# A change to a kernel

A Trainium2 kernel in raw Bass for eight cores. Each change is traced through the code before it is run; then its result is given, and at the end why.

## The inputs

From the reference program:

~~~python
kernel_name = 'mk_seq_postln_d1_jaxref_1024_c6b7c8'
~~~

The reference program's inputs, by name, type and shape, before any split over the cores:

~~~text
L0_attn_x: float32 [8, 2048, 1024]
L0_attn_Wq: float32 [1024, 1024]
L0_attn_bq: float32 [1024]
L0_attn_Wk: float32 [1024, 1024]
L0_attn_bk: float32 [1024]
L0_attn_Wv: float32 [1024, 1024]
L0_attn_bv: float32 [1024]
L0_attn_Wo: float32 [1024, 1024]
L0_attn_bo: float32 [1024]
L0_attn_Wrf: float32 [1, 16, 64, 64]
L0_ffn_base_W: float32 [1024, 1024]
L0_ffn_base_b: float32 [1024]
L0_ffn_disc_mu: float32 [8, 1024]
L0_ffn_disc_sigma: float32 [8, 1024]
L0_ffn_down_W: float32 [8, 1024, 64]
L0_ffn_down_b: float32 [8, 64]
L0_ffn_up_W: float32 [8, 64, 1024]
L0_ffn_up_b: float32 [8, 1024]
L0_ffn_conv_W: float32 [8, 1024, 1024]
L0_ffn_conv_b: float32 [8, 1024]
~~~

## The kernel

This version passes the check below. Parts that the changes do not touch are left out, as marked.

~~~python
from contextlib import ExitStack
import numpy as np
import concourse.bass as bass
import concourse.mybir as mybir
from concourse.bass_utils import run_bass_kernel_spmd
F32 = mybir.dt.float32
BF16 = mybir.dt.bfloat16
AF = mybir.ActivationFunctionType
ALU = mybir.AluOpType
AX = mybir.AxisListType
NCORES = 8
L = 2048
D = 1024
C = 8
LT = 16
E = 8
EPS_ATTN = 1e-6
EPS_LN = 1e-5
W3_H = 0
W3_MSEL = 2048
W3_WD = 3072
W3_WU = 3584
W3_CB = 4104
W3_BB = 3072
Y_MSTAT = 3072
Y_MCOLS = 3312
Y_LTERM = 3328
Y_DISC = 3456
Y_MTMP = 3648
S_EX = 1
S_T = 2
S_DEN = 3
S_LN = 4
S_WO = 7
S_ADD = 8
S_RS = 9
S_AP = 10
S_X2T = 11
NSTEP = S_X2T + 31
NST = 6
HELD = (6, 7, 8)
LAST = [6, 7, 8, 0, 9, 1, 10, 2, 11, 3, 12, 13, 4, 14, 15, 5]
PART = (3, 7, 11, 14, 15)
BSTEP = [33, 34, 35, 36, 37, 38, 39, 40]
def build_program():
    nc = bass.Bass("TRN2", target_bir_lowering=False)
    def din(name, shape, dt=F32):
        return nc.dram_tensor(name, shape, dt, kind="ExternalInput").ap()
# ... lines 49 to 69 left out
    out = nc.dram_tensor("out", [L, D], F32, kind="ExternalOutput").ap()
    out_t = out.rearrange("(t p) d -> t p d", p=128)
    with ExitStack() as ctx:
        def sb(name, shape, dt=BF16):
            return ctx.enter_context(nc.sbuf_tensor(name, shape, dt))
        def pst(name):
            return ctx.enter_context(nc.psum_tensor(name, [128, 512], F32))
        xt = sb("xt", [128, 16384])
        xr = sb("xr", [128, 16384])
        ekr = sb("ekr", [128, 16384])
        w1 = sb("w1", [128, 8192])
        w2 = sb("w2", [128, 8192])
        w3 = sb("w3", [128, 8192])
        w4 = sb("w4", [128, 8192])
        yt = sb("yt", [128, 8192])
        gt = sb("gt", [128, 8192])
        kring = sb("kring", [128, 3072])
        nring = sb("nring", [128, 1024])
# ... lines 88 to 95 left out
        dcol = sb("dcol", [128, 24], F32)
        dbf = sb("dbf", [128, 16])
        dprow = sb("dprow", [1, 128])
# ... lines 99 to 118 left out
        bias = ekr.bitcast(F32)[:, 4352:5376]
        bqw = gt[:, 4096:6144].rearrange("p (k c m) -> p k c m", k=2, c=C)
        pb = [pst(f"pb{i}") for i in range(8)]
        pbb = [p.bitcast(BF16) for p in pb]
        def sem(name):
            return ctx.enter_context(nc.semaphore(name))
# ... lines 125 to 144 left out
        y_mm = sem("y_mm")
# ... lines 146 to 148 left out
        n_mm = sem("n_mm")
        g_mm = sem("g_mm")
# ... lines 151 to 164 left out
        y_ev = sem("y_ev")
        g_eva = sem("g_eva")
# ... lines 167 to 177 left out
        v_eps = sem("v_eps")
        v_nz = sem("v_nz")
        k2_sq = sem("k2_sq")
        acc_r = sem("acc_r")
# ... lines 182 to 184 left out
        dblk_ev = sem("dblk_ev")
        nt_ev = sem("nt_ev")
        g_evv = sem("g_evv")
        v_disc = sem("v_disc")
        b_col = sem("b_col")
        a_ev = sem("a_ev")
        b_ev = sem("b_ev")
        mx_rd = sem("mx_rd")
        sub_ad = sem("sub_ad")
# ... lines 194 to 210 left out
        nmb = sem("nmb")
        phn = sem("phn")
        g_hone = sem("g_hone")
        def kt(i):
            return kring[:, (i % 3) * 512:(i % 3) * 512 + 512]
        def k2(i):
            return kring[:, 1536 + (i % 3) * 512:2048 + (i % 3) * 512]
        def lnd(i):
            return kring.bitcast(F32)[:, (i % 2) * 512:(i % 2) * 512 + 512]
        def rd(i):
            return kring[:, 2048 + (i % 2) * 512:2560 + (i % 2) * 512]
        def phi(i):
            return ekr[:, (i % 8) * 512:(i % 8) * 512 + 512]
        def eqr(i):
            return ekr[:, 4096 + (i % 3) * 512:4608 + (i % 3) * 512]
        def subr(i):
            return ekr.bitcast(F32)[:, 2816 + (i % 3) * 512:3328 + (i % 3) * 512]
        def mxn(i):
            return mx[:, (i % 3) * 8:(i % 3) * 8 + 8]
        def dblk(c):
            return nring[:, c * 128:c * 128 + 128]
        def w0(c):
            return w0pb[:, c * 128:c * 128 + 128]
        def x2t(lt, kc):
            b = (lt // 4) * 4096 + kc * 512 + (lt % 4) * 128
            return xt[:, b:b + 128]
        G_EVA = [2, 3, 5, 6, 8, 9, 11, 12]
        G_EVV = [0, 1, 1, 2, 2, 3, 3, 4]
        def x2t_wait(e, lt):
            e.wait_ge(d_x2[lt % 2], 16 * (lt // 2 + 1))
            if lt >= 1:
                e.wait_ge(d_x2[(lt - 1) % 2], 16 * ((lt - 1) // 2 + 1))
        def ek4(i):
            ltb, c = divmod(i, 8)
            e = ekr[:, ltb * 4096:ltb * 4096 + 4096].rearrange("p (j f) -> p j f", j=4)
            return e[:, :, c * 128:c * 128 + 128]
        def lns(lt):
            return lnst[:, (lt % 4) * 20:(lt % 4) * 20 + 20]
        blk = ctx.enter_context(nc.Block())
        @blk.tensor
        def _(t):
            for i in range(33):
                if i < 32:
# ... lines 254 to 260 left out
                    for kc in range(C):
                        if i == 0 and kc % 2 == 0:
                            t.wait_ge(d_x0[kc // 2], 16)
                        mm = t.matmul(pb[i % 2][:, 0:512],
                                      w1[:, c * 1024 + kc * 128:c * 1024 + kc * 128 + 128],
                                      xt[:, ltb * 4096 + kc * 512:ltb * 4096 + kc * 512 + 512],
                                      start=(kc == 0), stop=(kc == C - 1))
                    mm.then_inc(k_mm, 1)
                if i >= 1:
                    n = i - 1
# ... lines 271 to 275 left out
                    for j in range(4):
                        o = pb[2 + n % 2][:, j * 128:j * 128 + 128]
                        t.matmul(o, kt(n)[:, j * 128:j * 128 + 128], w0(n % 8), start=True,
                                 stop=False)
                        mm = t.matmul(o, k2(n)[:, j * 128:j * 128 + 128], negmask_s[:],
                                      start=False, stop=True)
                    mm.then_inc(ek_mm, 1)
            t.wait_ge(ek_ex, 32)
            for g in range(16):
                half, kc = divmod(g, 8)
                if g >= 4:
                    t.wait_ge(y_ev, g - 3)
                for lt in range(LT):
                    if g == 0 and lt % 4 == 0:
                        t.wait_ge(d_xr[lt // 4], 16)
                    mm = t.matmul(pb[g % 4][:, 0:512],
                                  xr[:, lt * 1024 + kc * 128:lt * 1024 + kc * 128 + 128],
                                  ekr[:, lt * 1024 + half * 512:lt * 1024 + half * 512 + 512],
                                  start=(lt == 0), stop=(lt == LT - 1))
                mm.then_inc(y_mm, 1)
                if g == 1:
                    t.wait_ge(acc_a, 24)
                    t.wait_ge(d_const, 80)
                    for c in range(C):
                        mm = t.matmul(pb[4][:, c:c + 1], acc[:, c * 128:c * 128 + 128],
                                      onesf_s[:, 0:1], start=True, stop=True)
                    mm.then_inc(dcol_mm, 1)
                if g == 3:
                    t.wait_ge(d_ch, 1)
                    t.matmul(pb[5][:, 0:8], blk1_s[:], dcol[:, 0:8], start=True,
                             stop=True).then_inc(z_mm, 1)
                if g == 5:
                    t.wait_ge(d_ch, 5)
                    t.wait_ge(d_ident, 16)
                    for c in range(C):
                        t.matmul(pb[6 + c // 4][0:1, (c % 4) * 128:(c % 4) * 128 + 128],
                                 dbf[:, c:c + 1], identb_s[:], start=True, stop=True)
                    t.matmul(pb[4][0:1, 128:256], dbf[:, 8:9], identb_s[:], start=True,
                             stop=True).then_inc(drow_mm, 1)
                if g >= 8:
                    for i in (2 * g - 16, 2 * g - 15):
# ... lines 317 to 320 left out
                        if i >= 2:
                            t.wait_ge(a_ev, i - 1)
                        for j in range(4):
                            wb = (qh * 4 + j) * 1024 + qk * 128
                            mm = t.matmul(pb[6 + i % 2][:, j * 128:j * 128 + 128],
                                          w2[:, wb:wb + 128], w0(qh * 4 + j), start=True,
                                          stop=True)
                        mm.then_inc(a_mm, 1)
            t.wait_ge(b_col, 2)
            for c in range(C):
                o = pb[4 + c // 4][:, (c % 4) * 128:(c % 4) * 128 + 128]
                t.matmul(o, bqw[:, 0, c, :], w0(c), start=True, stop=False)
                mm = t.matmul(o, bqw[:, 1, c, :], w0(c), start=False, stop=True)
            mm.then_inc(b_mm, 1)
            t.wait_ge(d_wv, 16)
            t.wait_ge(d_wo, 16)
            t.wait_ge(d_rows, 16)
            t.wait_ge(drow_ev, 1)
            t.wait_ge(y_ev, 16)
            for s in range(C + 2):
                if s < C:
                    nb = pb[(0, 1, 6)[s % 3]]
                    if s == 2:
                        t.wait_ge(a_ev, 15)
                    if s >= 3:
                        t.wait_ge(nt_ev, s - 2)
                    for kc in range(C):
                        b = kc * 1024 + s * 128
                        t.matmul(nb[:, 0:128], w3[:, b:b + 128], yt[:, b:b + 128],
                                 start=(kc == 0), stop=False)
                    t.matmul(nb[:, 0:128], kring[0:1, s * 128:s * 128 + 128],
                             kring[0:1, 2048 + s * 128:2176 + s * 128],
                             start=False, stop=True).then_inc(n_mm, 1)
                if s >= 2:
                    c = s - 2
                    t.wait_ge(nt_ev, c + 1)
                    if c == 1:
                        t.wait_ge(b_ev, 1)
                    if c >= 2:
                        t.wait_ge(g_eva, G_EVA[c - 2])
                        if c % 2 == 1:
                            t.wait_ge(g_evv, G_EVV[c - 2])
                    for half in range(2):
                        o = pb[2 + 2 * (c % 2) + half][:, 0:512]
                        mm = t.matmul(o, nring[:, c * 128:c * 128 + 128],
                                      w4[:, c * 1024 + half * 512:c * 1024 + half * 512 + 512],
                                      start=True, stop=(c > 0))
                        if c == 0:
                            mm = t.matmul(o, dprow[:],
                                          kring[0:1, 1024 + half * 512:1536 + half * 512],
                                          start=False, stop=True)
                        mm.then_inc(g_mm, 1)
            def base(lt, oh, bank, alone):
                for kc in range(C):
                    wb = kc * 1024 + oh * 512
                    mm = t.matmul(bank[:, 0:512], x2t(lt, kc), w2[:, wb:wb + 512],
                                  start=(kc == 0), stop=(alone and kc == C - 1))
                return mm
            def base_aside(lt, oh, bank):
                x2t_wait(t, lt)
                base(lt, oh, bank, True).then_inc(base_mm, 1)
            for g in range(NSTEP):
                n = g
                if n < 32:
                    lt, half = divmod(n, 2)
                    if n == 0:
                        t.wait_ge(a_ev, 16)
                        t.wait_ge(nt_ev, 8)
                    if n >= 2:
                        t.wait_ge(s_ad, n - 1)
                    for kc in range(C):
                        wb = kc * 1024 + half * 512
                        mm = t.matmul(pb[n % 2][:, 0:512], x2t(lt, kc), w1[:, wb:wb + 512],
                                      start=(kc == 0), stop=(kc == C - 1))
                    mm.then_inc(s_mm, 1)
                n = g - S_WO
                if 0 <= n < 32:
                    lt, half = divmod(n, 2)
                    t.wait_ge(phn, 2 * lt + 2)
                    if n == 0:
                        t.wait_ge(g_eva, 12)
                        t.wait_ge(g_evv, 4)
                    if n >= 2:
                        t.wait_ge(res_ad, n - 1)
                    for c in range(C):
                        mm = t.matmul(pb[5 + half][:, 0:512],
                                      phi(2 * lt + c // 4)[:, (c % 4) * 128:(c % 4) * 128 + 128],
                                      gt[:, c * 1024 + half * 512:c * 1024 + half * 512 + 512],
                                      start=(c == 0), stop=(c == C - 1))
                    mm.then_inc(wo_mm, 1)
                if g in BSTEP:
                    i = BSTEP.index(g)
                    if i == 0:
                        t.wait_ge(d_wbase, 16)
                        t.wait_ge(s_ad, 32)
                    if i >= 2:
                        t.wait_ge(st_ad, i - 1)
                    base_aside(i // 2, i % 2, pb[i % 2])
                n = g - S_DEN
                if 0 <= n < 32:
                    if n == 0:
                        t.wait_ge(dblk_ev, 1)
                    t.wait_ge(d_t[n % 3], 16 * (n // 3 + 1))
                    if n >= 1:
                        t.wait_ge(den_ln, n)
                    for j in range(4):
                        mm = t.matmul(pb[4][:, j * 128:j * 128 + 128], dblk((n % 2) * 4 + j),
                                      phi(n)[:, j * 128:j * 128 + 128], start=True, stop=True)
                    mm.then_inc(den_mm, 1)
                if g == NSTEP - 1:
                    base_aside(4, 0, pb[2])
            def held(i, oh):
                base(HELD[i], oh, pb[2 * i + oh], False)
            base_aside(4, 1, pb[3])
            t.wait_ge(den_ln, 32)
            base_aside(5, 0, pb[4])
            t.wait_ge(res_ad, 32)
            base_aside(5, 1, pb[5])
            t.wait_ge(st_ad, 8)
            held(0, 0)
            t.wait_ge(l_ch, 4)
            t.matmul(pb[6][:, 0:8], onesf_s[:], lsum[:, 0:8], start=True,
                     stop=True).then_inc(loss_mm, 1)
            held(0, 1)
            t.wait_ge(st_ad, 10)
# ... lines 446 to 450 left out
            for ltb in range(4):
                if ltb >= 2:
                    t.wait_ge(h_ev, ltb - 1)
                for kc in range(C):
                    mm = t.matmul(pb[6 + ltb % 2][0:64, 0:512],
                                  w3[:, W3_WD + kc * 64:W3_WD + kc * 64 + 64],
                                  xt[:, ltb * 4096 + kc * 512:ltb * 4096 + kc * 512 + 512],
                                  start=(kc == 0), stop=(kc == C - 1))
                mm.then_inc(h_mm, 1)
            t.wait_ge(st_ad, 12)
            held(2, 0)
# ... lines 462 to 464 left out
            for kc in range(C):
                if kc % 2 == 0:
                    t.wait_ge(d_wct[kc // 2], 16)
                for oh in range(2):
                    mm = t.matmul(pb[6 + oh][0:65, 0:512],
                                  w3[:, W3_WU + kc * 65:W3_WU + kc * 65 + 65],
                                  wc[:, kc * 1024 + oh * 512:kc * 1024 + oh * 512 + 512],
                                  start=(kc == 0), stop=(kc == C - 1))
            mm.then_inc(m_mm, 1)
            for i, lt in enumerate(LAST):
                if i >= 4:
                    t.wait_ge(o_ap, i - 3)
                for oh in range(2):
                    bank = pb[2 * (i % 4) + oh]
                    if lt >= NST:
                        if lt not in HELD:
                            base(lt, oh, bank, False)
                        t.matmul(bank[:, 0:512], identb_s[:],
                                 xr[:, lt * 1024 + oh * 512:lt * 1024 + oh * 512 + 512],
                                 start=False, stop=False)
                    if i == 0 and oh == 0:
                        t.wait_ge(m_ev, 1)
                        t.wait_ge(mb_ad, 1)
                        t.wait_ge(g_hone, 1)
                    mm = t.matmul(bank[:, 0:512], w3[0:65, W3_H + lt * 128:W3_H + lt * 128 + 128],
                                  w3[0:65, W3_MSEL + oh * 512:W3_MSEL + oh * 512 + 512],
                                  start=(lt < NST), stop=True)
                mm.then_inc(out_mm, 1)
        @blk.scalar
        def _(a):
            a.preload_act_table_set("natural_log_exp_and_others")
            a.wait_ge(d_const, 80)
            for i in range(33):
                if i < 32:
                    a.wait_ge(k_mm, i + 1)
                    if i >= 3:
                        a.wait_ge(ek_mm, i - 2)
                    a.activation(kt(i), pb[i % 2][:, 0:512], AF.Identity,
                                 bias=smallsb[:, 8 + i % 8:9 + i % 8], scale=1.0).then_inc(k_ev, 1)
                if i >= 1:
                    n = i - 1
                    a.wait_ge(ek_mm, n + 1)
                    a.activation(ek4(n), pb[2 + n % 2][:].rearrange("p (j f) -> p j f", j=4),
                                 AF.Exp, bias=0.0, scale=1.0).then_inc(ek_ex, 1)
            for g in range(16):
                half, kc = divmod(g, 8)
                a.wait_ge(y_mm, g + 1)
                a.activation(yt[:, kc * 1024 + half * 512:kc * 1024 + half * 512 + 512],
                             pb[g % 4][:, 0:512], AF.Identity, bias=0.0,
                             scale=1.0).then_inc(y_ev, 1)
            a.wait_ge(b_mm, 1)
            for half in range(2):
                x = a.activation(bias[:, half * 512:half * 512 + 512], pb[4 + half][:, 0:512],
                                 AF.Identity, bias=0.0, scale=1.0)
            x.then_inc(b_ev, 1)
            for c in range(C):
                for half in range(2 - c % 2):
                    a.wait_ge(g_mm, 2 * c + half + 1)
                    a.activation(gt[:, c * 1024 + half * 512:c * 1024 + half * 512 + 512],
                                 pb[2 + 2 * (c % 2) + half][:, 0:512], AF.Identity, bias=0.0,
                                 scale=1.0).then_inc(g_eva, 1)
            a.wait_ge(v_eps, 1)
            for g in range(NSTEP):
                n = g - S_LN
                if 0 <= n < 32:
                    a.wait_ge(den_mm, n + 1)
                    a.activation(lnd(n), pb[4][:, 0:512], AF.Ln, bias=0.0,
                                 scale=1.0).then_inc(den_ln, 1)
                    a.wait_ge(den_ln, n + 1)
                    if n >= 2:
                        a.wait_ge(phn, n - 1)
                    a.activation(rd(n), lnd(n), AF.Exp, bias=0.0, scale=-1.0).then_inc(rden, 1)
                n = g - S_EX
                if 0 <= n < 32:
                    a.wait_ge(sub_ad, n + 1)
                    if n >= 3:
                        a.wait_ge(d_t[n % 3], 16 * (n // 3))
                    a.activation(eqr(n), subr(n), AF.Exp, bias=0.0, scale=1.0).then_inc(eq_ex, 1)
                lt, odd = divmod(g - S_AP, 2)
                if 0 <= lt < LT and odd == 0:
                    ls = lns(lt)
                    a.wait_ge(nma, lt + 1)
                    a.activation(xr[:, lt * 1024:lt * 1024 + 512], zst[lt % 3][:, 0:512],
                                 AF.Identity, bias=ls[:, 16:17], scale=ls[:, 15:16])
                    a.activation(xr[:, lt * 1024 + 512:lt * 1024 + 1024],
                                 zst[lt % 3][:, 512:1024], AF.Identity, bias=ls[:, 16:17],
                                 scale=ls[:, 15:16]).then_inc(x2_ap, 1)
                lt, odd = divmod(g - S_RS, 2)
                if 0 <= lt < LT and odd == 0:
                    ls = lns(lt)
                    a.wait_ge(aga, lt + 1)
                    a.activation(ls[:, 14:15], ls[:, 13:14], AF.Ln, bias=epscol[:],
                                 scale=1.0).then_inc(lna, 1)
                    a.wait_ge(lna, lt + 1)
                    a.activation(ls[:, 15:16], ls[:, 14:15], AF.Exp, bias=0.0,
                                 scale=-0.5).then_inc(rsa, 1)
            a.wait_ge(v_bd, 3)
            for ltb in range(4):
                a.wait_ge(h_mm, ltb + 1)
                a.activation(w3[0:64, W3_H + ltb * 512:W3_H + ltb * 512 + 512],
                             pb[6 + ltb % 2][0:64, 0:512], AF.Relu, bias=bdcol[:],
                             scale=1.0).then_inc(h_ev, 1)
            a.wait_ge(m_mm, 1)
            a.activation(w3[0:64, W3_MSEL:W3_MSEL + 512], pb[6][0:64, 0:512], AF.Identity,
                         bias=0.0, scale=1.0)
            a.activation(w3[0:64, W3_MSEL + 512:W3_MSEL + 1024], pb[7][0:64, 0:512],
                         AF.Identity, bias=0.0, scale=1.0).then_inc(m_ev, 1)
            for s in range(LT + 1):
                if s >= 1:
# ... lines 574 to 578 left out
                    for oh in range(2):
                        x = a.activation(zst[i % 3][:, oh * 512:oh * 512 + 512],
                                         pb[2 * (i % 4) + oh][:, 0:512], AF.Identity,
                                         bias=ls[:, 16:17], scale=ls[:, 15:16])
                    x.then_inc(o_ap, 1)
                if s < LT:
                    ls = lns(s)
                    a.wait_ge(agb, s + 1)
                    a.activation(ls[:, 14:15], ls[:, 13:14], AF.Ln, bias=epscol[:],
                                 scale=1.0).then_inc(lnb, 1)
                    a.wait_ge(lnb, s + 1)
                    a.activation(ls[:, 15:16], ls[:, 14:15], AF.Exp, bias=0.0,
                                 scale=-0.5).then_inc(rsb, 1)
        @blk.vector
        def _(v):
            v.memset(epscol[:], EPS_LN).then_inc(v_eps, 1)
            v.memset(nring[:], 0.0).then_inc(v_nz, 1)
            v.wait_ge(d_const, 80)
            bq = smallsb[:, 0:8].unsqueeze(2).to_broadcast([128, 8, 128])
# ... lines 598 to 621 left out
            v.wait_ge(dcol_mm, 1)
            v.tensor_copy(dcol[:, 0:8], pb[4][:, 0:8]).then_inc(d_ch, 1)
            v.wait_ge(z_mm, 1)
            v.reciprocal(dcol[:, 8:16], pb[5][:, 0:8]).then_inc(d_ch, 1)
            v.wait_ge(d_ch, 2)
            v.tensor_mul(dcol[:, 16:24], dcol[:, 0:8], dcol[:, 8:16]).then_inc(d_ch, 1)
            v.wait_ge(d_ch, 3)
            v.tensor_scalar(dcol[:, 16:24], dcol[:, 16:24], EPS_ATTN, None,
                            ALU.add).then_inc(d_ch, 1)
            v.wait_ge(d_ch, 4)
            v.tensor_copy(dbf[:, 0:8], dcol[:, 0:8])
            v.tensor_copy(dbf[:, 8:16], dcol[:, 16:24]).then_inc(d_ch, 1)
            v.wait_ge(drow_mm, 1)
            v.tensor_copy(kring[0:1, 2048:2560], pb[6][0:1, 0:512])
            v.tensor_copy(kring[0:1, 2560:3072], pb[7][0:1, 0:512])
            v.tensor_scalar(dprow[:], pb[4][0:1, 128:256], 0.5, None,
                            ALU.mult).then_inc(drow_ev, 1)
            for i in range(16):
                v.wait_ge(a_mm, i + 1)
                v.tensor_copy(w1[:, i * 512:i * 512 + 512], pb[6 + i % 2][:, 0:512]).then_inc(a_ev, 1)
            for s in range(C + 2):
                if s < C:
                    c = s
                    nb = pb[(0, 1, 6)[s % 3]]
                    if c == 0:
                        v.wait_ge(v_nz, 1)
                    v.wait_ge(n_mm, c + 1)
                    v.tensor_scalar(nring[0:64, c * 128:c * 128 + 64], nb[0:64, 0:64],
                                    dcol[0:64, 8 + c:9 + c], None, ALU.mult)
                    v.tensor_scalar(nring[64:128, c * 128 + 64:c * 128 + 128],
                                    nb[64:128, 64:128], dcol[64:128, 8 + c:9 + c], None,
                                    ALU.mult).then_inc(nt_ev, 1)
                if s >= 2 and s % 2 == 1:
                    c = s - 2
                    v.wait_ge(g_mm, 2 * c + 2)
                    v.tensor_copy(gt[:, c * 1024 + 512:c * 1024 + 1024],
                                  pb[5][:, 0:512]).then_inc(g_evv, 1)
            v.wait_ge(g_mm, 16)
            for c in range(C):
                x = v.tensor_scalar(dblk(c), blk1_s[:], dcol[:, 16 + c:17 + c], None, ALU.mult)
            x.then_inc(dblk_ev, 1)
            def loss_weights():
                v.wait_ge(d_const, 80)
                mu3 = smallsb[:, 16:80].rearrange("p (c e) -> p c e", c=C)
                sg3 = smallsb[:, 80:144].rearrange("p (c e) -> p c e", c=C)
                mi3 = mtmp.rearrange("p (c e) -> p c e", c=C)
                v.tensor_mul(iv3[:, :, 0, :], sg3, sg3).then_inc(v_disc, 1)
                v.wait_ge(v_disc, 1)
                v.reciprocal(iv3[:, :, 0, :], iv3[:, :, 0, :]).then_inc(v_disc, 1)
                v.wait_ge(v_disc, 2)
                v.tensor_mul(mi3, mu3, iv3[:, :, 0, :]).then_inc(v_disc, 1)
                v.wait_ge(v_disc, 3)
                v.tensor_mul(iv3[:, :, 2, :], mu3, mi3).then_inc(v_disc, 1)
                v.tensor_scalar(iv3[:, :, 1, :], mi3, -2.0 / 1024.0, None, ALU.mult)
                v.wait_ge(v_disc, 4)
                v.tensor_scalar(iv3[:, :, 0, :], iv3[:, :, 0, :], 1.0 / 1024.0, None, ALU.mult)
                v.tensor_reduce(lsum[:, 8:16], iv3[:, :, 2, :].rearrange("p c e -> p e c"), AX.X,
                                ALU.add).then_inc(v_disc, 1)
                v.wait_ge(v_disc, 5)
                v.tensor_scalar(lsum[:, 8:16], lsum[:, 8:16], 1.0 / 1024.0, None,
                                ALU.mult).then_inc(v_disc, 1)
            iv3 = discw.rearrange("p (c k e) -> p c k e", c=C, k=3)
            def half_aside(i, b):
                lt, oh = divmod(i, 2)
                v.wait_ge(base_mm, i + 1)
                v.tensor_add(zf[lt][:, oh * 512:oh * 512 + 512], pb[b][:, 0:512],
                             xr[:, lt * 1024 + oh * 512:lt * 1024 + oh * 512 + 512]
                             ).then_inc(st_ad, 1)
            def moment(c, q):
                lo = PART[q - 1] + 1 if q else 0
                b = (lo // 4) * 4096 + c * 512 + (lo % 4) * 128
                x2t_wait(v, PART[q])
                v.bn_stats(mstat[:, c * 30 + q * 6:c * 30 + q * 6 + 6],
                           xt[:, b:b + (PART[q] + 1 - lo) * 128]).then_inc(mst_bn, 1)
            pending = []
            for g in range(NSTEP):
                lt, odd = divmod(g - S_AP, 2)
                if 0 <= lt < LT and odd == 0:
                    ls = lns(lt)
                    v.wait_ge(rsa, lt + 1)
                    v.scalar_tensor_tensor(ls[:, 16:17], ls[:, 12:13], -1.0, ls[:, 15:16],
                                           ALU.mult, ALU.mult).then_inc(nma, 1)
                n = g - S_ADD
                if 0 <= n < 32:
                    lt, half = divmod(n, 2)
                    z = zst[lt % 3][:, half * 512:half * 512 + 512]
                    ls = lns(lt)
                    v.wait_ge(wo_mm, n + 1)
                    if lt >= 3:
                        v.wait_ge(x2_ap, lt - 2)
                    v.tensor_add(z, pb[5 + half][:, 0:512],
                                 xr[:, lt * 1024 + half * 512:lt * 1024 + half * 512 + 512]
                                 ).then_inc(res_ad, 1)
                    v.wait_ge(res_ad, n + 1)
                    v.bn_stats(ls[:, half * 6:half * 6 + 6], z).then_inc(bna, 1)
                    if half == 1:
                        v.wait_ge(bna, n + 1)
                        v.bn_aggr(ls[:, 12:14], ls[:, 0:12]).then_inc(aga, 1)
                n = g
                if n < 32:
                    v.wait_ge(s_mm, n + 1)
                    if n == 0:
                        v.wait_ge(b_ev, 1)
                    if n >= 3:
                        v.wait_ge(eq_ex, n - 2)
                    v.tensor_add(subr(n), pb[n % 2][:, 0:512],
                                 bias[:, (n % 2) * 512:(n % 2) * 512 + 512]).then_inc(s_ad, 1)
                    v.wait_ge(s_ad, n + 1)
                    v.tensor_reduce(mxn(n), subr(n).rearrange("p (h f) -> p h f", h=8), AX.X,
                                    ALU.max, negate=True).then_inc(mx_rd, 1)
                if g == 2:
                    loss_weights()
                lt, odd = divmod(g - S_X2T - 1, 2)
                if 0 <= lt < LT and odd == 0:
                    if lt in PART:
                        pending.extend((c, PART.index(lt)) for c in range(C))
                n = len(pending) if g >= NSTEP - 1 else 1
                for c, q in pending[:n]:
                    moment(c, q)
                del pending[:n]
                if g - 1 in BSTEP:
                    half_aside(BSTEP.index(g - 1), BSTEP.index(g - 1) % 2)
            for c in range(C):
                moment(c, len(PART) - 1)
            v.wait_ge(mst_bn, 40)
            for c in range(C):
# ... lines 748 to 768 left out
            v.wait_ge(e_ch, 1)
            v.tensor_scalar(pick[:, 8:16], pb[6][:, 0:8], pick[:, 0:1], None,
                            ALU.is_equal).then_inc(e_ch, 1)
            v.wait_ge(e_ch, 2)
            v.scalar_tensor_tensor(pick[:, 16:24], pick[:, 8:16], -8.0, eidx_s[:], ALU.mult,
                                   ALU.add).then_inc(e_ch, 1)
            v.wait_ge(e_ch, 3)
            v.tensor_reduce(pick[:, 24:25], pick[:, 16:24], AX.X, ALU.min).then_inc(e_ch, 1)
            v.wait_ge(e_ch, 4)
            v.tensor_scalar(rowidx[:], pick[:, 24:25], 128.0, pidx_s[:], ALU.mult, ALU.add)
            v.tensor_copy(expidx[:], pick[:, 24:25]).then_inc(v_idx, 1)
            v.tensor_scalar(pick[0:64, 0:8], pick[0:64, 16:24], pick[0:64, 24:25], None,
                            ALU.is_equal).then_inc(v_bd, 1)
            v.wait_ge(v_bd, 1)
# ... lines 783 to 789 left out
            v.wait_ge(d_bb, 16)
            v.tensor_add(bb, bb, w3[64:65, W3_CB:W3_CB + 1024]).then_inc(v_cb, 1)
            v.wait_ge(m_mm, 1)
            v.wait_ge(v_cb, 1)
# ... lines 794 to 798 left out
            for s in range(LT + 1):
# ... lines 800 to 809 left out
                if s >= 1:
# ... lines 811 to 813 left out
                    v.scalar_tensor_tensor(ls[:, 16:17], ls[:, 12:13], -1.0, ls[:, 15:16],
                                           ALU.mult, ALU.mult).then_inc(nmb, 1)
                if s < LT:
                    ls = lns(s)
# ... lines 818 to 826 left out
        def _(sp):
            for dst, ext in ((smallsb, smalls), (onesf_s, onesf), (blk1_s, blk1),
                             (pidx_s, pidx), (eidx_s, eidx)):
                sp.dma_start(dst[:], ext).then_inc(d_const, 16)
            sp.wait_ge(n_mm, 8)
            sp.dma_start(bb, rows3[0:1, 2048:3072]).then_inc(d_bb, 16)
            for g in range(NSTEP):
# ... lines 834 to 840 left out
                lt, odd = divmod(g - S_X2T, 2)
                if 0 <= lt < LT and odd == 0:
                    sp.wait_ge(x2_ap, lt + 1)
                    if lt >= 2:
# ... lines 845 to 856 left out
        def _(g):
# ... lines 858 to 865 left out
                            ).then_inc(d_wk[i], 16)
            for i in range(1, 4):
                g.dma_start(xt[:, i * 4096:(i + 1) * 4096], xT[:, i * 4096:(i + 1) * 4096]
                            ).then_inc(d_xt[i - 1], 16)
            g.dma_start(identb_s[:], identb).then_inc(d_ident, 16)
            for i in range(4):
                g.dma_start(xr[:, i * 4096:(i + 1) * 4096].rearrange("p (t d) -> p t d", t=4),
                            xtok_t[:, i * 4:(i + 1) * 4, :]).then_inc(d_xr[i], 16)
            g.dma_start(w2[:], wq).then_inc(d_wq, 16)
            g.dma_start(w3[:], wv).then_inc(d_wv, 16)
            g.dma_start(w4[:], wo).then_inc(d_wo, 16)
            g.wait_ge(ek_mm, 32)
            g.dma_start(kring[0:1, 0:2048], rows3[0:1, 0:2048]).then_inc(d_rows, 16)
            g.wait_ge(a_mm, 16)
            g.dma_start(w2[:], wbase).then_inc(d_wbase, 16)
            g.wait_ge(n_mm, 8)
            g.memset(w3[64:65, W3_H:W3_H + 2048], 1.0).then_inc(g_hone, 1)
            g.wait_ge(g_hone, 1)
            for s in range(32 + S_LN):
                if s < 32:
                    s3 = subr(s).rearrange("p (h f) -> p h f", h=8)
                    g.wait_ge(mx_rd, s + 1)
                    g.tensor_add(s3, s3, mxn(s).unsqueeze(2).to_broadcast([128, 8, 64])
                                 ).then_inc(sub_ad, 1)
                n = s - S_LN
                if n >= 0:
                    g.wait_ge(rden, n + 1)
                    g.tensor_mul(phi(n), phi(n), rd(n)).then_inc(phn, 1)
            by_row = bass.IndirectOffsetOnAxis(ap=rowidx[:, 0:1], axis=0)
            g.wait_ge(wo_mm, 32)
            g.wait_ge(v_idx, 1)
            g.indirect_dma_start(w3[:, W3_WD:W3_WD + 512], None, downw, by_row
                                 ).then_inc(d_wd, 16)
            g.indirect_dma_start(w3[:, W3_WU:W3_WU + 520], None, wuaug, by_row
                                 ).then_inc(d_wu, 16)
            for i in range(4):
                g.indirect_dma_start(wc[:, i * 2048:(i + 1) * 2048], None, wct[i],
                                     by_row).then_inc(d_wct[i], 16)
            g.indirect_dma_start(w3[:, W3_CB:W3_CB + 1024], None, convb,
                                 bass.IndirectOffsetOnAxis(ap=expidx[:, 0:1], axis=0)
                                 ).then_inc(d_cb, 16)
    return nc
def _chunkT(wT):
    m = wT.shape[1]
    return np.ascontiguousarray(
        wT.reshape(8, 128, m).transpose(1, 0, 2).reshape(128, 8 * m))
def prep_inputs(inp):
# ... lines 913 to 940 left out
    aug = np.concatenate([upW.transpose(0, 2, 1),
                          upb[:, :, None]], axis=2)
    shared["wuaug"] = np.ascontiguousarray(
        aug.reshape(8, 8, 128, 65).transpose(0, 2, 1, 3).reshape(1024, 520))
# ... lines 945 to 973 left out
    shared["eidx"] = np.tile(np.arange(8, 16, dtype=f32), (128, 1))
# ... lines 975 to 986 left out
def kernel(**inputs):
    in_maps = prep_inputs(inputs)
    nc = build_program()
    res = run_bass_kernel_spmd(nc, in_maps, core_ids=list(range(NCORES)))
    return np.stack([np.asarray(r["out"], np.float32) for r in res.results], axis=0)
~~~

## The check

Each version is built for the chip and then run in the instruction-level simulator with its race detector on. The run must end, and the outputs must be finite and agree with the reference within bounds. A version can fail by a data race, a semaphore race, a deadlock, NaN or inf, wrong values, a read of memory that it has not written, or a refusal by the build. The simulator fills memory that was never written with NaN and refuses most reads of bytes that still belong to an earlier tile.

## Change 1, to the kernel above

~~~diff
--- before.py
+++ after.py
@@ -228,14 +228,12 @@
         def mxn(i):
             return mx[:, (i % 3) * 8:(i % 3) * 8 + 8]
         def dblk(c):
-            return nring[:, c * 128:c * 128 + 128]
+            return ekr[:, 10752 + c * 128:10880 + c * 128]
         def w0(c):
             return w0pb[:, c * 128:c * 128 + 128]
         def x2t(lt, kc):
             b = (lt // 4) * 4096 + kc * 512 + (lt % 4) * 128
             return xt[:, b:b + 128]
-        G_EVA = [2, 3, 5, 6, 8, 9, 11, 12]
-        G_EVV = [0, 1, 1, 2, 2, 3, 3, 4]
         def x2t_wait(e, lt):
             e.wait_ge(d_x2[lt % 2], 16 * (lt // 2 + 1))
             if lt >= 1:
@@ -336,40 +334,35 @@
             t.wait_ge(d_wo, 16)
             t.wait_ge(d_rows, 16)
             t.wait_ge(drow_ev, 1)
-            t.wait_ge(y_ev, 16)
-            for s in range(C + 2):
-                if s < C:
-                    nb = pb[(0, 1, 6)[s % 3]]
-                    if s == 2:
-                        t.wait_ge(a_ev, 15)
-                    if s >= 3:
-                        t.wait_ge(nt_ev, s - 2)
-                    for kc in range(C):
-                        b = kc * 1024 + s * 128
-                        t.matmul(nb[:, 0:128], w3[:, b:b + 128], yt[:, b:b + 128],
-                                 start=(kc == 0), stop=False)
-                    t.matmul(nb[:, 0:128], kring[0:1, s * 128:s * 128 + 128],
-                             kring[0:1, 2048 + s * 128:2176 + s * 128],
-                             start=False, stop=True).then_inc(n_mm, 1)
-                if s >= 2:
-                    c = s - 2
-                    t.wait_ge(nt_ev, c + 1)
-                    if c == 1:
-                        t.wait_ge(b_ev, 1)
-                    if c >= 2:
-                        t.wait_ge(g_eva, G_EVA[c - 2])
-                        if c % 2 == 1:
-                            t.wait_ge(g_evv, G_EVV[c - 2])
-                    for half in range(2):
-                        o = pb[2 + 2 * (c % 2) + half][:, 0:512]
-                        mm = t.matmul(o, nring[:, c * 128:c * 128 + 128],
-                                      w4[:, c * 1024 + half * 512:c * 1024 + half * 512 + 512],
-                                      start=True, stop=(c > 0))
-                        if c == 0:
-                            mm = t.matmul(o, dprow[:],
-                                          kring[0:1, 1024 + half * 512:1536 + half * 512],
-                                          start=False, stop=True)
-                        mm.then_inc(g_mm, 1)
+            def fold_n(c):
+                nb = pb[6 + c % 2]
+                if c == 0:
+                    t.wait_ge(y_ev, 16)
+                    t.wait_ge(a_ev, 16)
+                if c >= 2:
+                    t.wait_ge(nt_ev, c - 1)
+                for kc in range(C):
+                    b = kc * 1024 + c * 128
+                    t.matmul(nb[:, 0:128], w3[:, b:b + 128], yt[:, b:b + 128],
+                             start=(kc == 0), stop=False)
+                t.matmul(nb[:, 0:128], kring[0:1, c * 128:c * 128 + 128],
+                         kring[0:1, 2048 + c * 128:2176 + c * 128],
+                         start=False, stop=True).then_inc(n_mm, 1)
+            def fold_g(c):
+                t.wait_ge(nt_ev, c + 1)
+                if c >= 1:
+                    t.wait_ge(g_eva, c)
+                    t.wait_ge(g_evv, c)
+                for half in range(2):
+                    o = pb[2 + half][:, 0:512]
+                    mm = t.matmul(o, nring[:, c * 128:c * 128 + 128],
+                                  w4[:, c * 1024 + half * 512:c * 1024 + half * 512 + 512],
+                                  start=True, stop=(c > 0))
+                    if c == 0:
+                        mm = t.matmul(o, dprow[:],
+                                      kring[0:1, 1024 + half * 512:1536 + half * 512],
+                                      start=False, stop=True)
+                    mm.then_inc(g_mm, 1)
             def base(lt, oh, bank, alone):
                 for kc in range(C):
                     wb = kc * 1024 + oh * 512
@@ -385,7 +378,6 @@
                     lt, half = divmod(n, 2)
                     if n == 0:
                         t.wait_ge(a_ev, 16)
-                        t.wait_ge(nt_ev, 8)
                     if n >= 2:
                         t.wait_ge(s_ad, n - 1)
                     for kc in range(C):
@@ -393,13 +385,21 @@
                         mm = t.matmul(pb[n % 2][:, 0:512], x2t(lt, kc), w1[:, wb:wb + 512],
                                       start=(kc == 0), stop=(kc == C - 1))
                     mm.then_inc(s_mm, 1)
+                if g < 4:
+                    fold_n(2 * g)
+                if 1 <= g <= 4:
+                    fold_g(2 * g - 2)
+                if g < 4:
+                    fold_n(2 * g + 1)
+                if 1 <= g <= 4:
+                    fold_g(2 * g - 1)
                 n = g - S_WO
                 if 0 <= n < 32:
                     lt, half = divmod(n, 2)
                     t.wait_ge(phn, 2 * lt + 2)
                     if n == 0:
-                        t.wait_ge(g_eva, 12)
-                        t.wait_ge(g_evv, 4)
+                        t.wait_ge(g_eva, 8)
+                        t.wait_ge(g_evv, 8)
                     if n >= 2:
                         t.wait_ge(res_ad, n - 1)
                     for c in range(C):
@@ -420,6 +420,7 @@
                 if 0 <= n < 32:
                     if n == 0:
                         t.wait_ge(dblk_ev, 1)
+                        t.wait_ge(b_ev, 1)
                     t.wait_ge(d_t[n % 3], 16 * (n // 3 + 1))
                     if n >= 1:
                         t.wait_ge(den_ln, n)
@@ -517,14 +518,13 @@
                 x = a.activation(bias[:, half * 512:half * 512 + 512], pb[4 + half][:, 0:512],
                                  AF.Identity, bias=0.0, scale=1.0)
             x.then_inc(b_ev, 1)
-            for c in range(C):
-                for half in range(2 - c % 2):
-                    a.wait_ge(g_mm, 2 * c + half + 1)
-                    a.activation(gt[:, c * 1024 + half * 512:c * 1024 + half * 512 + 512],
-                                 pb[2 + 2 * (c % 2) + half][:, 0:512], AF.Identity, bias=0.0,
-                                 scale=1.0).then_inc(g_eva, 1)
             a.wait_ge(v_eps, 1)
             for g in range(NSTEP):
+                if 1 <= g <= 4:
+                    for c in (2 * g - 2, 2 * g - 1):
+                        a.wait_ge(g_mm, 2 * c + 1)
+                        a.activation(gt[:, c * 1024:c * 1024 + 512], pb[2][:, 0:512],
+                                     AF.Identity, bias=0.0, scale=1.0).then_inc(g_eva, 1)
                 n = g - S_LN
                 if 0 <= n < 32:
                     a.wait_ge(den_mm, n + 1)
@@ -639,24 +639,21 @@
             for i in range(16):
                 v.wait_ge(a_mm, i + 1)
                 v.tensor_copy(w1[:, i * 512:i * 512 + 512], pb[6 + i % 2][:, 0:512]).then_inc(a_ev, 1)
-            for s in range(C + 2):
-                if s < C:
-                    c = s
-                    nb = pb[(0, 1, 6)[s % 3]]
-                    if c == 0:
-                        v.wait_ge(v_nz, 1)
-                    v.wait_ge(n_mm, c + 1)
-                    v.tensor_scalar(nring[0:64, c * 128:c * 128 + 64], nb[0:64, 0:64],
-                                    dcol[0:64, 8 + c:9 + c], None, ALU.mult)
-                    v.tensor_scalar(nring[64:128, c * 128 + 64:c * 128 + 128],
-                                    nb[64:128, 64:128], dcol[64:128, 8 + c:9 + c], None,
-                                    ALU.mult).then_inc(nt_ev, 1)
-                if s >= 2 and s % 2 == 1:
-                    c = s - 2
-                    v.wait_ge(g_mm, 2 * c + 2)
-                    v.tensor_copy(gt[:, c * 1024 + 512:c * 1024 + 1024],
-                                  pb[5][:, 0:512]).then_inc(g_evv, 1)
-            v.wait_ge(g_mm, 16)
+            def scale_n(c):
+                nb = pb[6 + c % 2]
+                if c == 0:
+                    v.wait_ge(v_nz, 1)
+                v.wait_ge(n_mm, c + 1)
+                v.tensor_scalar(nring[0:64, c * 128:c * 128 + 64], nb[0:64, 0:64],
+                                dcol[0:64, 8 + c:9 + c], None, ALU.mult)
+                v.tensor_scalar(nring[64:128, c * 128 + 64:c * 128 + 128],
+                                nb[64:128, 64:128], dcol[64:128, 8 + c:9 + c], None,
+                                ALU.mult).then_inc(nt_ev, 1)
+            def take_g(c):
+                v.wait_ge(g_mm, 2 * c + 2)
+                v.tensor_copy(gt[:, c * 1024 + 512:c * 1024 + 1024], pb[3][:, 0:512]
+                              ).then_inc(g_evv, 1)
+            v.wait_ge(y_mm, 16)
             for c in range(C):
                 x = v.tensor_scalar(dblk(c), blk1_s[:], dcol[:, 16 + c:17 + c], None, ALU.mult)
             x.then_inc(dblk_ev, 1)
@@ -729,7 +726,15 @@
                     v.wait_ge(s_ad, n + 1)
                     v.tensor_reduce(mxn(n), subr(n).rearrange("p (h f) -> p h f", h=8), AX.X,
                                     ALU.max, negate=True).then_inc(mx_rd, 1)
-                if g == 2:
+                if g < 4:
+                    scale_n(2 * g)
+                if 1 <= g <= 4:
+                    take_g(2 * g - 2)
+                if g < 4:
+                    scale_n(2 * g + 1)
+                if 1 <= g <= 4:
+                    take_g(2 * g - 1)
+                if g == 5:
                     loss_weights()
                 lt, odd = divmod(g - S_X2T - 1, 2)
                 if 0 <= lt < LT and odd == 0:
~~~

### Trace

1. Hunks in order.
 - `dblk(c)` moves from `nring` to `ekr[:, 10752 + c * 128:...]`; `G_EVA` and `G_EVV` go.
 - PE: the joint fold loop with its `t.wait_ge(y_ev, 16)` becomes `fold_n` (banks 6, 7; `n_mm`, `nt_ev`) and `fold_g` (banks 2, 3; `g_mm`, `g_eva`, `g_evv`).
 - PE step loop: `nt_ev, 8` is dropped at n == 0; the folds run in steps 0 to 4.
 - PE at S_WO: thresholds become 8 and 8. At S_DEN: `b_ev, 1` is added.
 - ACT: the `gt` evacuation moves to steps 1 to 4, one bank-2 half per c.
 - DVE: `scale_n` and `take_g` move into the step loop; `dblk` is built after `y_mm, 16`; `loss_weights` moves from g == 2 to g == 5.

2. Does the new `dblk` overlap anything in `ekr`? `phi` takes 0:4096 and `eqr` 4096:5632. `subr` is fp32 2816:4352, which is bf16 5632:8704. `bias` is fp32 4352:5376, which is bf16 8704:10752. `dblk` takes 10752:11776 and so begins where `bias` ends. The old `ekr` contents are read by the Y matmuls, and `v.wait_ge(y_mm, 16)` stands before the write. The aliases in lines 99 to 118 are left out, so nothing is claimed about them. PE reads it after `dblk_ev`, so the producer is ordered.

3. Are names and operands legal? `fold_n`, `fold_g`, `scale_n` and `take_g` are each defined before their step loop. DVE reads PSUM in fp32 and writes SBUF; each matmul output fits one bank. `nring` still follows `v_nz` through `scale_n(0)`, and no `dblk` write hits it any longer. This closes.

4. Which waits went with the removed PE block? `t.wait_ge(y_ev, 16)` stood before every PE use of bank 0 after the Y loop. It now stands inside `fold_n(0)`. At g = 0 the score matmul comes earlier: `mm = t.matmul(pb[n % 2][:, 0:512], ...)` with n = 0 writes bank 0. The last reader of bank 0 is ACT evacuating Y group 12. PE's last wait in the Y loop is at g = 15: `y_ev` >= 12, which covers groups 0 to 11. The n == 0 wait is `a_ev, 16`, which DVE raises after `a_mm`; no printed DVE wait there carries `y_ev` 13. Lines 317 to 320 are left out, as are the `b_col` producer lines. On the printed lines the bank-0 write and the ACT read of group 12 are unordered. In time the read has probably finished long before, because PE still has three Y groups, A and B to run. This is a possible race, to be weighed below.

5. Banks 6 and 7 in `fold_n(0)` follow `a_ev, 16`, so the A copies are done. From c = 2, `nt_ev, c - 1` covers the reader of the same bank. Banks 2 and 3 in `fold_g(0)` follow `y_ev, 16`. From c = 1, `g_eva, c` and `g_evv, c` cover both evacuations. Bank 4, read into `bias`, is reused at S_DEN after `b_ev, 1`, and bank 5 at S_WO later still. These accesses hold.

6. Can the queues make progress? Trace with counts.
 - PE g = 0: S(0), `fold_n(0)`, `fold_n(1)`. `n_mm` reaches 2.
 - DVE g = 0: `b_ev`, add, reduce; `scale_n(0)`, `scale_n(1)`. `nt_ev` is 2, `mx_rd` is 1.
 - PE g = 1: S(1), `fold_n(2)` (nt_ev 1), `fold_g(0)`, `fold_n(3)` (nt_ev 2), then `fold_g(1)` needs `g_eva` 1 and `g_evv` 1. ACT at g = 1 takes c = 0 on `g_mm` 1; DVE at g = 1 runs `take_g(0)` on `g_mm` 2. PE passes: `g_mm` is 4 and `n_mm` is 4.
 - ACT g = 1: c = 1 waits `g_mm` 3 and runs; `g_eva` is 2.

7. What is next on ACT at g = 1? With S_EX = 1, n = 0: `a.wait_ge(sub_ad, n + 1)`, thus `sub_ad` >= 1. Its only printed incrementer is GPSIMD's `g.tensor_add(s3, s3, ...).then_inc(sub_ad, 1)`. That loop sits behind `g.wait_ge(n_mm, 8)`, the memset and `g.wait_ge(g_hone, 1)`. No hunk touches that stream. So ACT holds at step 1 until `n_mm` is 8, with `g_eva` at 2.

8. Can PE bring `n_mm` to 8 with `g_eva` at 2? PE g = 2: S(2) needs `s_ad` 1, met. `fold_n(4)` needs `nt_ev` 3, met by `scale_n(2)` in DVE's step 1; `n_mm` becomes 5. `fold_g(2)` needs `nt_ev` 3, `g_eva` 2, `g_evv` 2, all met by step 1. `fold_n(5)` needs `nt_ev` 4, met; `n_mm` becomes 6. Then `fold_g(3)` needs `g_eva` >= 3. The third `g_eva` increment is ACT's c = 2 at g = 2, which follows the blocked `sub_ad` wait in ACT's program order.

9. The cycle is therefore: PE at `fold_g(3)` waits for `g_eva` 3; ACT waits for `sub_ad` 1; GPSIMD waits for `n_mm` 8; `n_mm` stands at 6, because `fold_n(6)` and `fold_n(7)` come at PE g = 3, behind the blocked wait. Could reordering free it? The Trainium skill's PSUM page says the ACT, DVE and GPSIMD queues are strict FIFO, and its TensorE page limits PE reordering to weight loads. Neither lets an engine step round a semaphore wait. In the former code all eight folds ran before the step loop, so GPSIMD's wait was met before ACT asked for `sub_ad`. Now the folds are interleaved with work that needs GPSIMD, and the cycle has no slack.

10. Remaining places, briefly. `loss_weights` at g = 5 comes after `scale_n(7)`, hence after `n_mm` 8, so fold reads of `yt` are finished if its scratch lies there. SP also holds at `sp.wait_ge(n_mm, 8)` ahead of its step loop, a second victim of the same cycle. The `gt` writes for c = 4, 5 over `bqw` follow `g_mm`, which PE raises after the B matmuls.

11. Weighing. Two faults stand: the unordered bank-0 write at g = 0, earlier in program order but dependent on the detector seeing an overlap that timing makes unlikely; and the three-engine cycle, which occurs on every schedule with the printed waits. The forecast is a hang, with PE at `fold_g(3)`, ACT at `sub_ad` 1 and GPSIMD at `n_mm` 8. A data race on bank 0 is the alternative.

Verdict before the run: it deadlocks (chance of passing: 2 in 100).

### Result

The version failed with a data race.

~~~text
PsumBankConflict: PSUM bank conflict (core 0): PE WRITE(pb0) and the earlier Activation READ(pb0) both use PSUM bank 0, partitions 0-31, and nothing orders them: the earlier instruction is Activation instruction #77 and engine PE is only synchronized with Activation instructions through #76.
Prior Instruction I-2589 : ACT Activation out=[dt.bfloat16@yt_set+4608:[[8192, 128], [1, 512]]] in=[dt.float32@pb0_set:[[512, 128], [1, 512]], 0, 1, 0] func=ActivationFunctionType.Identity  update:S[y_ev]++1
Current Instruction I-1064 :  PE Matmult out=[dt.float32@pb0_set:[[512, 128], [1, 512]]] in=[dt.bfloat16@w1_set:[[8192, 128], [1, 512]], dt.bfloat16@xt_set:[[16384, 128], [1, 128]]] start_tensor_calc=True stop_tensor_calc=False tile_size=(128, 128) tile_position=(0, 0) 
~~~

## Trying a fix

Step 4 found this: the PE write is the first score matmul into pb0; Activation instruction #77, writing yt_set+4608, is the group 12 evacuation raising y_ev to 13, while PE holds only 12. The y_ev wait belongs before that matmul. The cycle of step 9 also needs the GPSIMD memset moved.

~~~diff
--- before.py
+++ after.py
@@ -338,5 +338,4 @@
                 nb = pb[6 + c % 2]
                 if c == 0:
-                    t.wait_ge(y_ev, 16)
                     t.wait_ge(a_ev, 16)
                 if c >= 2:
@@ -378,4 +377,5 @@
                     lt, half = divmod(n, 2)
                     if n == 0:
+                        t.wait_ge(y_ev, 16)
                         t.wait_ge(a_ev, 16)
                     if n >= 2:
@@ -884,7 +884,4 @@
             g.wait_ge(a_mm, 16)
             g.dma_start(w2[:], wbase).then_inc(d_wbase, 16)
-            g.wait_ge(n_mm, 8)
-            g.memset(w3[64:65, W3_H:W3_H + 2048], 1.0).then_inc(g_hone, 1)
-            g.wait_ge(g_hone, 1)
             for s in range(32 + S_LN):
                 if s < 32:
@@ -897,4 +894,7 @@
                     g.wait_ge(rden, n + 1)
                     g.tensor_mul(phi(n), phi(n), rd(n)).then_inc(phn, 1)
+            g.wait_ge(n_mm, 8)
+            g.memset(w3[64:65, W3_H:W3_H + 2048], 1.0).then_inc(g_hone, 1)
+            g.wait_ge(g_hone, 1)
             by_row = bass.IndirectOffsetOnAxis(ap=rowidx[:, 0:1], axis=0)
             g.wait_ge(wo_mm, 32)
~~~

PE now holds y_ev 16 before reusing banks 0 and 1. GPSIMD can raise sub_ad during the folds, so ACT reaches the third g_eva and PE brings n_mm to 8, which frees SP before the first denominator needs d_t. The memset still follows all fold reads of w3 and precedes the g_hone wait. The remaining risk is an alias in the left-out lines, chiefly over the new dblk columns or yt. Chance of passing: 80 in 100.

The patched version failed with a data race.

~~~text
RaceCondition: Serialization hazard (Pool instruction with Q7 core 4 writing SBUF partitions 64-79 then Pool instruction with Q7 core 0 writing SBUF partitions 64-79): the earlier instruction is Pool instruction #95 and engine Pool is only synchronized with Pool instructions through #93 when the current instruction issues; two Q7 cores both reading, or both writing, the same 16 SBUF partitions at the same time can corrupt data and hang the Pool engine (seen on trn2 hardware). Make the Pool engine wait for the earlier instruction's completion before it issues the current one.
Earlier instruction:
I-4497 :  PL TensorTensor out=[dt.bfloat16@ekr_set+3584:[[16384, 128], [1, 512]]] in=[dt.bfloat16@ekr_set+3584:[[16384, 128], [1, 512]], dt.bfloat16@kring_set+2560:[[3072, 128], [1, 512]]] op=AluOpType.mult  update:S[phn]++1
Current instruction:
[cut]
~~~

### A second try, on top of the first

The bank-0 race is gone and the run got past the folds, but the first patch fell short where it put the memset. Pool instruction #95 is the last `g.tensor_mul`: n = 31 gives phi at ekr 3584 and rd at kring 2560, and it raises phn to 32. The loop ends in four multiplies, #92 to #95. The last `rden` wait carries only ACT's `phn` 30, hence #93. Cores are counted from the operand's start partition, so in a memset starting at 64 core 0 serves partitions 64-79, which core 4 serves in the multiply. The current instruction is cut; that memset is the next Pool compute instruction. `n_mm` 8 says nothing of the multiply. Pool must wait for `phn` 32, directly before the memset; the existing `g_hone` wait covers what follows.

~~~diff
--- before.py
+++ after.py
@@ -895,4 +895,5 @@
                     g.tensor_mul(phi(n), phi(n), rd(n)).then_inc(phn, 1)
             g.wait_ge(n_mm, 8)
+            g.wait_ge(phn, 32)
             g.memset(w3[64:65, W3_H:W3_H + 2048], 1.0).then_inc(g_hone, 1)
             g.wait_ge(g_hone, 1)
~~~

The 32 multiplies each raise phn once, so waiting for 32 proves that #95 and its predecessors on each core are complete before core 0 touches partitions 64-79. The count is reached by Pool's own earlier instructions, so no deadlock is added. The memset still precedes PE's g_hone wait by a long chain. What remains is a possible alias in left-out lines used late in the kernel. Chance of passing: 86 in 100.

The patched version passed the check.

The run confirms that the patched version is free of both reported races and ends; it was not run on a chip. The patch cures both faults. `y_ev` 16 asks for more than banks 0 and 1 need, where 14 would do, but the changed code already waited for 16 in `fold_n(0)`, next in PE's order. The full 16 is first needed by `fold_g(0)`, which reuses banks 2 and 3; `fold_n(0)` reads only the first-half groups of `yt`. The memset gives up its early place, and moving it was not tested alone. The first forecast's chain through SP to `d_t` rests on left-out lines.

## Why change 1 failed

The bank check refuses any pair of accesses by two engines to one PSUM bank and quadrant that no semaphore orders, however far apart in time. Before the change, `t.wait_ge(y_ev, 16)` stood ahead of the fold loop and so ahead of every score matmul. The Trainium skill's PSUM page says that two engines on one bank and quadrant at once raise a collision error, and mostly give wrong data. On a chip PE still has groups 13 to 15, the last eight A groups and the B matmuls to do first, so an actual overlap is unlikely.

The second race came from the first patch. The skill's GPSIMD page says that consecutive Pool instructions are no barrier between the Q7 cores: each starts the next instruction when its own share is done. Two instructions with different start partitions can therefore put two cores on the same 16 partitions. In the kernel before the change, the memset and its `g_hone` wait came before every printed Pool compute instruction, so no multiply could still be running.

The trace in hindsight. Step 4 found the pair and the count. Its estimate that the read has probably finished long before is fair as to time; the error is the weight drawn from it, "a possible race" in step 4 and "dependent on the detector seeing an overlap" in step 11, which made the verdict name the deadlock. The check asks only whether a semaphore orders the two accesses, so the missing order was certain on every schedule. PE's own order shows which fault comes first: S(0) at g = 0 stands ahead of `fold_n(0)`, while the hang of steps 7 to 9 needs `fold_g(3)` at g = 2.

That hang recounts correctly: `n_mm` 6, `g_eva` 2, `sub_ad` 0. No run shows it, because the race stopped the first simulation and the first patch already moved the memset. The patched version lacks it: `g.wait_ge(n_mm, 8)` now comes after the whole Pool loop, so no `sub_ad` increment stands behind it. Steps 5 and 6 hold.

To carry over. When a wait moves from before a block into a helper called later, list every PSUM bank and SBUF buffer accessed between the old place and the new, and compare the last semaphore count waited for with the count that the earlier reader or writer raises. A missing order ranks as certain under a detector that judges by synchronization, however far apart the accesses look in time.
